# A change to a kernel

A Trainium2 kernel in raw Bass. Each change is traced through the code before it is run; then its result is given, and at the end why.

## The inputs

The reference program's inputs, by name, type and shape:

~~~text
x: float32 [128, 32, 128]
ctx_2048: float32 [128, 257, 256]
mask_BxS2_if0: int32 [128, 257]
L0_xattn_Wq: float32 [128, 1024]
L0_xattn_Wkv: float32 [256, 2048]
L0_xattn_null_kv: float32 [2, 64]
L0_xattn_Wout: float32 [1024, 128]
L0_xattn_ln_scale: float32 [128]
L0_xattn_ln_bias: float32 [128]
L0_attn_Wq: float32 [128, 128]
L0_attn_bq: float32 [128]
L0_attn_Wk: float32 [128, 128]
L0_attn_bk: float32 [128]
L0_attn_Wv: float32 [128, 128]
L0_attn_bv: float32 [128]
L0_attn_Wo: float32 [128, 128]
L0_attn_bo: float32 [128]
L0_attn_temperature: float32 []
L0_attn_landmark_idx: int32 [64]
L0_ffn_w_router: float32 [8, 128]
L0_ffn_w_up: float32 [8, 512, 128]
L0_ffn_b_up: float32 [8, 512]
L0_ffn_w_down: float32 [8, 128, 512]
L0_ffn_b_down: float32 [8, 128]
L1_xattn_W_in: float32 [128, 128]
L1_xattn_b_in: float32 [128]
L1_xattn_g_res: float32 [128]
L1_xattn_g_init: float32 [256]
L1_attn_in_proj_w: float32 [512, 128]
L1_attn_conv_weight: float32 [256, 4]
L1_attn_conv_bias: float32 [256]
L1_attn_A_log: float32 [16]
L1_attn_D: float32 [256]
L1_attn_delta_w: float32 [16, 256]
L1_attn_delta_b: float32 [16]
L1_attn_B_w: float32 [16, 256]
L1_attn_C_w: float32 [16, 256]
L1_attn_out_proj_w: float32 [128, 256]
L1_ffn_scale: float32 [128]
L1_ffn_gate_w: float32 [16, 128]
L1_ffn_gate_b: float32 [16]
L1_ffn_mlp1_w: float32 [16, 256, 128]
L1_ffn_mlp1_b: float32 [16, 256]
L1_ffn_mlp2_w: float32 [16, 128, 128]
L1_ffn_mlp2_b: float32 [16, 128]
L2_xattn_w_qkv: float32 [384, 128]
L2_xattn_w_proj: float32 [128, 128]
L2_xattn_b_proj: float32 [128]
L2_attn_ln1_w: float32 [128]
L2_attn_ln1_b: float32 [128]
L2_attn_ln2_w: float32 [128]
L2_attn_ln2_b: float32 [128]
L2_attn_Wr: float32 [128, 128]
L2_attn_Wk: float32 [128, 128]
L2_attn_Wv: float32 [128, 128]
L2_attn_Wo: float32 [128, 128]
L2_attn_decay: float32 [128]
L2_attn_u: float32 [128]
L2_attn_Wfk: float32 [512, 128]
L2_attn_Wfv: float32 [128, 512]
L2_attn_Wfr: float32 [128, 128]
L2_ffn_in_proj_w: float32 [384, 128]
L2_ffn_in_proj_b: float32 [384]
L2_ffn_out_w: float32 [128, 128]
L2_ffn_out_b: float32 [128]
L2_ffn_ln1_g: float32 [128]
L2_ffn_ln1_b: float32 [128]
L2_ffn_router_w: float32 [8, 128]
L2_ffn_router_b: float32 [8]
L2_ffn_w1: float32 [8, 128, 128]
L2_ffn_b1: float32 [8, 128]
L2_ffn_w2: float32 [8, 128, 128]
L2_ffn_b2: float32 [8, 128]
L2_ffn_ln2_g: float32 [128]
L2_ffn_ln2_b: float32 [128]
L3_xattn_W_in: float32 [128, 128]
L3_xattn_b_in: float32 [128]
L3_xattn_g_res: float32 [128]
L3_xattn_g_init: float32 [256]
L3_attn_W_qkv: float32 [384, 128]
L3_attn_W_out: float32 [128, 128]
L3_attn_b_out: float32 [128]
L3_attn_rel_emb: float32 [257, 16]
L3_ffn_W1: float32 [512, 128]
L3_ffn_b1: float32 [512]
L3_ffn_W2: float32 [128, 512]
L3_ffn_b2: float32 [128]
~~~

## The kernel

This version passes the check below. Parts that the changes do not touch are left out, as marked.

~~~python
from contextlib import ExitStack
import numpy as np
import concourse.bass as bass
from concourse import mybir
ALU = mybir.AluOpType
ACT = mybir.ActivationFunctionType
F32 = mybir.dt.float32
I32 = mybir.dt.int32
AX = mybir.AxisListType.X
ds = bass.ds
B, S, D = 128, 32, 128
TOK = B * S
P = 128
TILES = TOK // P
BT = P // S
CHUNK = 512
TC = CHUNK // P
CHUNKS = TOK // CHUNK
BC = CHUNK // S
KEYS = 257
C = 256
H16 = 16
DH = 8
EPS = 1e-5
LOG_TINY = -87.33654
LOG_PASS = -1e-3
PATCH_DECAY = float(-np.expm1(LOG_PASS))
PATCH_GAIN = float(np.exp(LOG_PASS))
class Chain:
    def __init__(self, eng, sem, base=0, per=None):
        self.eng, self.sem, self.base, self.per, self.n = eng, sem, base, per, 0
    def __call__(self, ins):
        self.n += 1
        ins.then_inc(self.sem, 1)
        self.eng.wait_ge(self.sem, self.base + self.n)
    def done(self):
        assert self.per is None or self.n == self.per, f"chain {self.sem} has {self.n} links, not {self.per}"
class Core:
    def __init__(self, nc, ctx, args):
        self.nc, self.ctx, self.a = nc, ctx, args
        self.sems = []
    def sem(self, name):
        self.sems.append(self.nc.alloc_semaphore(name=name))
        return self.sems[-1]
# ... lines 45 to 58 left out
def buffers(nc, ctx):
    def sb(name, shape, dt=F32):
        return ctx.enter_context(nc.sbuf_tensor(name, list(shape), dt))
    def ps(name, shape):
        return ctx.enter_context(nc.psum_tensor(name, list(shape), F32))
    return sb, ps
def bcast(ap, axis, n):
    ap = ap.unsqueeze(axis)
    shape = list(ap.shape)
    shape[axis] = n
    return ap.broadcast_to(shape)
# ... lines 70 to 72 left out
    ctx = Stage(k)
# ... lines 74 to 76 left out
        sb, ps = buffers(nc, ctx)
# ... lines 78 to 80 left out
        sums = sb(f"{name}_sums", [P, TILES])
# ... lines 82 to 89 left out
        rows = sb(f"{name}_rows", [P, 2, D])
        xn = sb(f"{name}_xn", [P, BANKS, TC, D])
        psT = ps(f"{name}_psT", [P, BANKS, CHUNK])
        loaded = k.sem(f"{name}_loaded")
        warmed = k.sem(f"{name}_warmed")
        stats_done = k.sem(f"{name}_stats_done")
        link = k.sem(f"{name}_link")
# ... lines 97 to 106 left out
        stored = [k.sem(f"{name}_stored{c}") for c in range(CHUNKS)]
# ... lines 108 to 114 left out
        rstd, scale = rs[:, 0], rs[:, 1 if twice else 0]
# ... lines 116 to 128 left out
            def _(sp):
                if by_rows:
                    sp.dma_start(rows[:, 0, :], k.a[gain].unsqueeze(0).broadcast_to([P, D])).then_inc(loaded, 16)
                    sp.dma_start(rows[:, 1, :], k.a[bias].unsqueeze(0).broadcast_to([P, D])).then_inc(loaded, 16)
                elif gain:
                    sp.dma_start(cols[:, 0:1], k.a[gain].unsqueeze(1)).then_inc(loaded, 16)
                    if bias:
                        sp.dma_start(cols[:, 1:2], k.a[bias].unsqueeze(1)).then_inc(loaded, 16)
                if fetch:
                    fetch(sp)
# ... lines 139 to 323 left out
                def _(pe):
                    for c in range(CHUNKS):
                        if whole:
                            pe.wait_ge(finished, c + 1)
                        else:
                            pe.wait_ge(applied[c], TC)
                        if c >= BANKS:
                            pe.wait_ge(stored[c - BANKS], 1)
                        for t in range(TC):
                            mm = pe.transpose(psT[:, c % BANKS, t * P:(t + 1) * P], rows_out(c)[:, t], k.ident[:])
                        mm.then_inc(turned, 1)
# ... lines 335 to 343 left out
def mixture(k, norm, name, E, UT, dest, kind, wr, br, wu, bu, wd, bd):
    nc = k.nc
    ctx = Stage(k)
# ... lines 347 to 354 left out
    with ctx:
        sb, ps = buffers(nc, ctx)
# ... lines 357 to 379 left out
        loaded = k.sem(f"{name}_loaded")
# ... lines 381 to 409 left out
        mixed = k.sem(f"{name}_mixed")
        link = k.sem(f"{name}_link")
# ... lines 412 to 414 left out
        with nc.Block() as block:
# ... lines 416 to 474 left out
            def _(act):
                if not swiglu:
                    act.sem_inc(act_done, ACT_FREE)
                act.wait_ge(loaded, LOADS * 16)
                with act.Fori(0, CHUNKS // 2) as i:
                    for b in range(2):
# ... lines 481 to 483 left out
                        for n in range(N):
                            if swiglu:
                                act.wait_ge(clamp_done, c * N + n + 1 + BANKS)
                                act.wait_ge(act_done, c * N + n + 1)
                                act.activation(sig[:, n % 2, :], clamped[:, n % 2, :], ACT.Sigmoid,
                                               scale=1.702).then_inc(sigmoid_done, 1)
                            else:
                                act.wait_ge(up_done, c * N + n + 1)
                                act.wait_ge(down_done, c * E + n // UT + 1)
                                act.activation(hT[:, n % SLOTS, :], psH[:, n % BANKS, :], ACT.Gelu,
                                               bias=b_up[:, n:n + 1]).then_inc(act_done, 1)
            @block.vector
            def _(v):
                v.sem_inc(mixed, YB)
                if swiglu:
                    v.sem_inc(clamp_done, BANKS)
                v.wait_ge(loaded, LOADS * 16)
                with v.Fori(0, CHUNKS // 2) as i:
                    for b in range(2):
# ... lines 503 to 513 left out
                        v.tensor_tensor(lg[:], lg[:], bcast(mx[:], 2, E), ALU.subtract).then_inc(shifted, 1)
# ... lines 515 to 541 left out
                        for e in range(E + LAG):
# ... lines 543 to 548 left out
                            for t in range(TC):
                                at = dest[:, ds(c * CHUNK + t * P, P)]
                                mix = v.scalar_tensor_tensor(
                                    out=at, in0=psY[:, e % YB, t * P:(t + 1) * P],
                                    scalar=by[:, b, t, e:e + 1], in1=at, op0=ALU.mult, op1=ALU.add)
                            mix.then_inc(mixed, 1)
                            v.wait_ge(mixed, c * E + e + 1 + YB)
                            if e == 1:
                                v.wait_ge(weights_turned, c + 1)
                                v.tensor_copy(wtT[:], psR[0:E, :]).then_inc(weightsT_ready, 1)
                            if e == 3:
                                v.wait_ge(bias_summed, c + 1)
# ... lines 561 to 696 stand in the diff
        sb, ps = buffers(nc, ctx)
        w = sb(f"{name}_w", [P, D])
        b_row = sb(f"{name}_b_row", [P, D])
        g_row = sb(f"{name}_g_row", [P, D])
# ... lines 701 to 708 stand in the diff
        psP = ps(f"{name}_psP", [P, 2, CHUNK])
        xs_ready = k.sem(f"{name}_xs_ready")
        projected = k.sem(f"{name}_projected")
# ... lines 712 to 715 left out
        FREE = 2
        with nc.Block() as block:
            @block.scalar
            def _(act):
                act.sem_inc(xs_ready, FREE)
                with act.Fori(0, CHUNKS // 2) as i:
                    for b in range(2):
                        c = i * 2 + b
                        act.wait_ge(projected, c + 1)
                        act.activation(xs[:, b, :], k.XT[:, ds(c * CHUNK, CHUNK)], ACT.Copy).then_inc(xs_ready, 1)
            @block.tensor
            def _(pe):
                pe.sem_inc(projected, FREE)
                pe.wait_ge(loaded, 48)
                with pe.Fori(0, CHUNKS // 2) as i:
                    for b in range(2):
                        c = i * 2 + b
                        pe.wait_ge(xs_ready, c + 1 + FREE)
                        pe.wait_ge(added, c + 1)
                        for t in range(TC):
                            mm = pe.matmul(psP[:, b, t * P:(t + 1) * P], xs[:, b, t * P:(t + 1) * P], w[:],
                                           start=True, stop=True)
                        mm.then_inc(projected, 1)
# ... lines 739 to 744 stand in the diff
                        g.wait_ge(added, c + 1)
                        at = k.DR[:, ds(c * CHUNK, CHUNK)].rearrange("p (t d) -> p t d", t=TC)
                        g.tensor_tensor(patch[:, b], at, bcast(g_row[:], 1, TC), ALU.mult).then_inc(scaled, 1)
                        g.wait_ge(scaled, c + 1)
                        g.tensor_tensor(patch[:, b], patch[:, b], bcast(b_row[:], 1, TC),
                                        ALU.add).then_inc(patch_ready, 1)
            @block.vector
            def _(v):
                v.sem_inc(added, FREE)
                with v.Fori(0, CHUNKS // 2) as i:
                    for b in range(2):
                        c = i * 2 + b
                        v.wait_ge(patch_ready, c + 1)
                        v.wait_ge(projected, c + 1 + FREE)
                        rows = patch[:, b].rearrange("p t d -> p (t d)")
                        v.tensor_tensor(rows, rows, psP[:, b], ALU.add).then_inc(summed, 1)
                        v.wait_ge(summed, c + 1)
                        at = k.X[:, ds(c * CHUNK, CHUNK)]
                        v.tensor_tensor(at, at, rows, ALU.add).then_inc(added, 1)
def layer1_attn(k):
    nc = k.nc
    ctx = Stage(k)
    G = 4
    HALVES = CHUNKS // G
    with ctx:
        sb, ps = buffers(nc, ctx)
# ... lines 771 to 779 left out
        ones = sb("m_ones", [P, P])
# ... lines 781 to 792 left out
        loaded = k.sem("m_loaded")
        def fetch(sp):
# ... lines 795 to 801 left out
        ones_set = k.sem("m_ones_set")
# ... lines 803 to 817 left out
        spread = k.sem("m_spread")
# ... lines 819 to 821 left out
        link = k.sem("m_link")
        conv_link = k.sem("m_conv_link")
        gate_link = k.sem("m_gate_link")
        with nc.Block() as block:
            @block.gpsimd
            def _(g):
                g.memset(ones[:], 1.0).then_inc(ones_set, 1)
# ... lines 829 to 890 left out
            def _(act):
# ... lines 892 to 908 left out
                def decay(h):
# ... lines 910 to 1004 left out
def network(k, norm, name, wu, bu, wd, bd=None, wg=None, ternary=False):
    nc = k.nc
    N = 4
    ctx = Stage(k)
    with ctx:
        sb, ps = buffers(nc, ctx)
# ... lines 1011 to 1023 left out
        loaded = k.sem(f"{name}_loaded")
        def fetch(sp):
# ... lines 1026 to 1036 left out
        psG = ps(f"{name}_psG", [P, 2, CHUNK])
        mean_set = k.sem(f"{name}_mean_set")
        sums_ready = k.sem(f"{name}_sums_ready")
        sums_spread = k.sem(f"{name}_sums_spread")
        weights_ready = k.sem(f"{name}_weights_ready")
        link = k.sem(f"{name}_link")
# ... lines 1043 to 1051 left out
        FREE = 2
        LOADS = 2 + (bu is not None) + (bd is not None) + (wg is not None)
        gated = wg is not None
        with nc.Block() as block:
            @block.gpsimd
            def _(g):
                if ternary:
                    g.memset(mean[:], 1.0 / (N * P * D)).then_inc(mean_set, 1)
                if gated:
                    with g.Fori(0, CHUNKS // 2) as i:
                        for b in range(2):
                            c = i * 2 + b
                            g.wait_ge(down_done, c + 1)
                            for n in range(N):
                                g.wait_ge(relu_done, c * N + n + 1)
                                g.tensor_tensor(hT[:, b, n], relu[:, n], relu[:, n],
                                                ALU.mult).then_inc(hidden_ready, 1)
            @block.tensor
            def _(pe):
                pe.sem_inc(down_done, FREE)
                pe.wait_ge(loaded, LOADS * 16)
                if ternary:
                    pe.wait_ge(mean_set, 1)
                    pe.wait_ge(sums_ready, 2)
                    pe.matmul(psG[:, 0, 0:2], mean[:], rowsum[:], start=True, stop=True).then_inc(sums_spread, 1)
# ... lines 1077 to 1098 left out
            def _(act):
                act.wait_ge(loaded, LOADS * 16)
                with act.Fori(0, CHUNKS // 2) as i:
                    for b in range(2):
                        c = i * 2 + b
                        act.wait_ge(down_done, c + 1)
                        act.activation(xs[:, b], k.XT[:, ds(c * CHUNK, CHUNK)], ACT.Copy).then_inc(xs_ready, 1)
                        for n in range(N):
# ... lines 1107 to 1109 left out
                            act.activation(relu[:, n] if gated else hT[:, b, n], psH[:, n], ACT.Relu,
                                           bias=b_up[:, n:n + 1] if bu else 0.0).then_inc(relu_done, 1)
                        if gated:
                            act.wait_ge(gate_in, c + 1)
                            act.wait_ge(added, c + 1)
                            act.activation(gate[:, b], psG[:, b], ACT.Sigmoid).then_inc(gate_ready, 1)
            @block.vector
            def _(v):
                ln = Chain(v, link)
                if ternary:
                    v.wait_ge(loaded, LOADS * 16)
                    for j, w in enumerate((w_up, w_down)):
# ... lines 1122 to 1124 left out
                        v.tensor_reduce(rowsum[:, j:j + 1], low[:], AX, ALU.add).then_inc(sums_ready, 1)
                        v.wait_ge(sums_ready, j + 1)
# ... lines 1127 to 1129 left out
                    for j, w in enumerate((w_up, w_down)):
# ... lines 1131 to 1134 left out
                        v.tensor_tensor(flat, flat, low[:], ALU.subtract).then_inc(weights_ready, 1)
                        v.wait_ge(weights_ready, j + 1)
                v.sem_inc(added, FREE)
                with v.Fori(0, CHUNKS // 2) as i:
                    for b in range(2):
                        c = i * 2 + b
                        v.wait_ge(down_done, c + 1 + FREE)
                        at = k.X[:, ds(c * CHUNK, CHUNK)]
# ... lines 1143 to 1147 left out
                        else:
                            rows = gate[:, b].rearrange("p (t d) -> p t d", t=TC)
                            v.tensor_tensor(rows, psY[:, b].rearrange("p (t d) -> p t d", t=TC),
                                            bcast(b_row[:], 1, TC), ALU.add).then_inc(scaled, 1)
                            v.wait_ge(scaled, c + 1)
                            v.tensor_tensor(at, at, gate[:, b], ALU.add).then_inc(added, 1)
# ... lines 1154 to 1161 stand in the diff
    nc = k.nc
    ctx = Stage(k)
    WAY = 2 * BC
    with ctx:
        sb, ps = buffers(nc, ctx)
        w_rkv = sb("r_w_rkv", [P, 3, D])
        w_out = sb("r_w_out", [P, D])
        decay = sb("r_decay", [P, 1])
# ... lines 1170 to 1193 left out
        mixed = sb("r_mixed", [P, 2, CHUNK])
        loaded = k.sem("r_loaded")
        def fetch(sp):
            sp.dma_start(w_rkv[:], k.a["L2_attn_w_rkv"]).then_inc(loaded, 16)
            sp.dma_start(w_out[:], k.a["L2_attn_w_out"]).then_inc(loaded, 16)
            sp.dma_start(decay[:], k.a["L2_attn_decay"].unsqueeze(1)).then_inc(loaded, 16)
# ... lines 1200 to 1420 left out
def layer3_attn(k):
    nc = k.nc
    ctx = Stage(k)
    G = 4
    V = DH + 1
    W = TC * G * S
    with ctx:
        sb, ps = buffers(nc, ctx)
# ... lines 1429 to 1432 left out
        bias = sb("a_bias", [P, G, G * S])
# ... lines 1434 to 1446 left out
        loaded = k.sem("a_loaded")
# ... lines 1448 to 1470 left out
        ones_set = k.sem("a_ones_set")
# ... lines 1472 to 1640 left out
    ctx = Stage(k)
    with ctx:
        sb, ps = buffers(nc, ctx)
# ... lines 1644 to 1646 left out
        rows = sb(f"{name}_rows", [P, 2, TC, D])
        psP = ps(f"{name}_psP", [P, 2, CHUNK])
        loaded = k.sem(f"{name}_loaded")
# ... lines 1650 to 1653 left out
        FREE = 2
        with nc.Block() as block:
            @block.sync
            def _(sp):
                sp.dma_start(w[:], k.a[w_name]).then_inc(loaded, 16)
                sp.dma_start(b_row[:], k.a[b_name].partition_broadcast(P)).then_inc(loaded, 16)
            @block.scalar
            def _(act):
                with act.Fori(0, CHUNKS // 2) as i:
                    for b in range(2):
                        c = i * 2 + b
                        act.wait_ge(projected, c + 1)
                        act.activation(xs[:, b, :], k.XT[:, ds(c * CHUNK, CHUNK)], ACT.Copy).then_inc(xs_ready, 1)
            @block.tensor
            def _(pe):
                pe.sem_inc(projected, FREE)
                pe.wait_ge(loaded, 32)
                with pe.Fori(0, CHUNKS // 2) as i:
                    for b in range(2):
                        c = i * 2 + b
                        pe.wait_ge(xs_ready, c + 1)
                        pe.wait_ge(added, c + 1)
                        for t in range(TC):
                            mm = pe.matmul(psP[:, b, t * P:(t + 1) * P], xs[:, b, t * P:(t + 1) * P], w[:],
                                           start=True, stop=True)
                        mm.then_inc(projected, 1)
# ... lines 1680 to 1694 left out
    ctx = Stage(k)
# ... lines 1696 to 1699 left out
        sb, ps = buffers(nc, ctx)
# ... lines 1701 to 1716 left out
        loaded = k.sem("b_loaded")
# ... lines 1718 to 1747 left out
        stored = k.sem("b_stored")
# ... lines 1749 to 1927 left out
def layer2_xattn(k):
    nc = k.nc
    ctx = Stage(k)
# ... lines 1931 to 1936 left out
    SC = 4
    Q_AT, K_AT, OUT_AT = 9, 10, 3
    with ctx:
        sb, ps = buffers(nc, ctx)
# ... lines 1941 to 1960 left out
        loaded = k.sem("x_loaded")
# ... lines 1962 to 1992 left out
        picked = k.sem("x_picked")
# ... lines 1994 to 1998 left out
        with nc.Block() as block:
# ... lines 2000 to 2173 left out
            def _(act):
# ... lines 2175 to 2203 left out
                def exponentials(n, b, rows, first):
                    for r in rows:
# ... lines 2206 to 2208 left out
                        act.activation(sc[:, b % SC, r], psS[:, r, 0:NK], ACT.Exp, bias=mx[:, b % 2, r:r + 1],
                                       accum_out=sm[:, b % SC, r:r + 1]).then_inc(exp_done, 1)
# ... lines 2211 to 2237 left out
            def _(v):
# ... lines 2239 to 2259 left out
                def pick(n, c, first):
                    q, j = c // G, c % G
                    v.wait_ge(context_done, n + 1)
                    if not (first and c == 0):
                        v.wait_ge(picked, n)
                    v.nop(nofuse=True)
                    v.tensor_tensor(om[:], psO[:].rearrange("p (q i) -> p q i", q=G),
                                    bcast(own_head[:], 2, S), ALU.mult).then_inc(masked, 1)
                    v.wait_ge(masked, n + 1)
                    v.tensor_reduce(ot[:, q % 2, j * S:(j + 1) * S], om[:].rearrange("p q i -> p i q"),
                                    AX, ALU.add).then_inc(picked, 1)
# ... lines 2271 to 2301 left out
                copy(B - 2, BC - 2, False)
                pick(B - 3, BC - 3, False)
                copy(B - 1, BC - 1, False)
                pick(B - 2, BC - 2, False)
                pick(B - 1, BC - 1, False)
                add(CHUNKS, NG - 1)
def layer0_attn(k):
    nc = k.nc
    G = 4
    V = DH + 1
    REG = 1e-6
    NL = 64
    k_dram = nc.dram_tensor("l_k_dram", (TILES, P, G, G * S), F32).ap()
# ... lines 2315 to 2320 stand in the diff
        A = sb("l_A", [P, S, H16, S])
        kernel_matrices(k, q_dram, k_dram, A, r_dram)
        read = {"w_out": sb("y_w_out", [P, D]),
# ... lines 2324 to 2326 left out
        loaded = k.sem("y_loaded")
        pt_loaded = [k.sem(f"y_pt{n}_loaded") for n in range(2)]
        def fetch(sp):
            sp.dma_start(read["w_out"][:], k.a["L0_attn_WoT"]).then_inc(loaded, 16)
            sp.dma_start(read["own_batch"][:], k.a["own_batch"]).then_inc(loaded, 16)
            sp.dma_start(read["b_row"][:], k.a["L0_attn_bo"].partition_broadcast(P)).then_inc(loaded, 16)
# ... lines 2333 to 2339 stand in the diff
    return m // 8 * 64 + m % 8 * 4 + i // 4 * 32 + i % 4
def kernel_matrices(k, q_dram, k_dram, A, r_dram):
    nc = k.nc
    G = 4
    V = DH + 1
    ctx = Stage(k)
    with ctx:
        sb, ps = buffers(nc, ctx)
# ... lines 2348 to 2366 left out
        loaded = k.sem("l_loaded")
        def fetch(sp):
# ... lines 2369 to 2371 left out
            sp.dma_start(b_tok[:], k.a["L0_attn_b_tok"].partition_broadcast(P)).then_inc(loaded, 16)
            sp.dma_start(temp[:], k.a["L0_attn_temperature"].partition_broadcast(P)).then_inc(loaded, 16)
# ... lines 2374 to 2384 left out
        squared = k.sem("l_squared")
# ... lines 2386 to 2397 left out
        k_stored = [k.sem(f"l_k{n}_stored") for n in range(2)]
        k_placed = k.sem("l_k_placed")
        r_stored = [k.sem(f"l_r{t}_stored") for t in range(TC)]
# ... lines 2401 to 2403 left out
        with nc.Block() as block:
# ... lines 2405 to 2502 left out
            def _(act):
# ... lines 2504 to 2509 left out
                def left(i, m):
                    if i:
                        act.wait_ge(scores_done, (i - 1) * 2 * G + (m + 1) * G)
                    for f in range(m * 2, m * 2 + 2):
                        act.wait_ge(in_done, i * 4 + f + 1)
                        for low in (0, 2 * S):
                            x = act.activation(lk[low:low + S, f], psA[low:low + S, f % 2], ACT.Identity,
                                               scale=-2.0, bias=b_kq2[low:low + S, f:f + 1])
                        x.then_inc(in_read, 1)
                def squares(i):
                    act.wait_ge(tok_read, (i + 1) * TC)
                    if i:
                        act.wait_ge(norm_ready, i)
                    act.activation(sq[:], tok[:, :, 0:2 * D], ACT.Square).then_inc(squared, 1)
# ... lines 2524 to 2527 left out
                def right_sides(i):
                    for t in range(TC):
                        if i:
                            act.wait_ge(r_stored[t], i * 16)
                        for half in range(2):
                            act.wait_ge(right_done[half], i * TC + t + 1)
                            act.activation(rb[:, t, :, half * 8:half * 8 + 8].rearrange("p b h d -> p h b d"),
                                           psR[0:S, half, 0:8 * G * V].rearrange("p (h b d) -> p h b d", h=8, b=G),
                                           ACT.Copy).then_inc(right_read[half], 1)
# ... lines 2537 to 2579 left out
            def _(v):
# ... lines 2581 to 2595 left out
                def tokens(i):
                    if i:
                        v.wait_ge(vm_ready, i)
                        v.wait_ge(squared, i)
# ... lines 2600 to 2602 left out
                def norms(i):
                    v.wait_ge(squared, i + 1)
                    v.tensor_reduce(norm[:].rearrange("p t m h -> p t (m h)"),
                                    sq[:].rearrange("p t (h d) -> p t h d", d=DH), AX, ALU.add).then_inc(norm_ready, 1)
# ... lines 2607 to 2632 left out
                for i in range(CHUNKS):
# ... lines 2634 to 2637 left out
                        right_operand(i + 1)
                    turn_queries(i)
# ... lines 2640 to 2646 stand in the diff
    PART = 8
    ctx = Stage(k)
    with ctx:
        sb, ps = buffers(nc, ctx)
# ... lines 2651 to 2654 left out
        idx_i = sb("s_idx_i", [P, NL], I32)
        idx = sb("s_idx", [P, NL])
        wrap = sb("s_wrap", [P, NL])
        pos = sb("s_pos", [P, S])
        hit = sb("s_hit", [P, S, NL])
        cnt = sb("s_cnt", [P, S])
        land = sb("s_land", [P, S])
        land_i = sb("s_land_i", [P, S], I32)
        any_f = sb("s_any_f", [P, S // RUN])
# ... lines 2664 to 2669 stand in the diff
        solved = k.sem("s_solved")
        stored = k.sem("s_stored")
        with nc.Block() as block:
            @block.sync
            def _(sp):
# ... lines 2675 to 2689 stand in the diff
                ln(v.tensor_tensor(idx[:], idx[:], wrap[:], ALU.add))
                ln(v.tensor_scalar(idx[:], idx[:], 0.0, float(S - 1), ALU.max, ALU.min))
                ln(v.tensor_tensor(hit[:], bcast(idx[:], 1, S), bcast(pos[:], 2, NL), ALU.is_equal))
                ln(v.tensor_reduce(cnt[:], hit[:], AX, ALU.add))
# ... lines 2694 to 2696 left out
                ln(v.tensor_scalar(diag[:], diag[:], REG, None, ALU.mult))
                ln(v.tensor_copy(land_i[:], land[:]))
                ln(v.tensor_reduce(any_f[:], land[:].rearrange("p (m n) -> p m n", n=RUN), AX, ALU.max))
                ln(v.tensor_copy(any_i[:], any_f[:]))
                v.wait_ge(rr_loaded, 16)
                def eliminate(n):
# ... lines 2703 to 2716 left out
                    for lo in range(n + 1, S, 2 * PART):
# ... lines 2718 to 2721 left out
                        ln(v.tensor_tensor(rr[:, lo:hi], rr[:, lo:hi], part, ALU.subtract))
                def substitute(n):
                    for lo in range(0, n, 2 * PART):
                        hi = min(n, lo + 2 * PART)
                        part = tmp_r[:, 0:hi - lo]
                        ln(v.tensor_tensor(part, bcast(A[:, lo:hi, :, n], 3, V), bcast(rr[:, n], 1, hi - lo), ALU.mult))
                        ln(v.tensor_tensor(rr[:, lo:hi], rr[:, lo:hi], part, ALU.subtract))
                def guarded(flag, steps):
# ... lines 2730 to 2732 left out
                    with v.Else():
                        v.sem_inc(link, ln.n - before)
                        v.wait_ge(link, ln.n)
# ... lines 2736 to 2743 stand in the diff
                v.tensor_tensor(rr[:], rr[:], bcast(bcast(land[:], 2, H16), 3, V), ALU.mult).then_inc(solved, 1)
def landmark_read(k, q_dram, y_dram, read, loaded, pt_loaded):
    nc = k.nc
    G = 4
    V = DH + 1
    ctx = Stage(k)
    with ctx:
        sb, ps = buffers(nc, ctx)
# ... lines 2752 to 2757 left out
        rows = sb("y_rows", [P, TC, D])
        psO = ps("y_psO", [P, 2, 2, CHUNK])
        psP = ps("y_psP", [P, 2, CHUNK])
        y_loaded = [k.sem(f"y_y{t}_loaded") for t in range(TC)]
# ... lines 2762 to 2767 left out
        link = k.sem("y_link")
        with nc.Block() as block:
            @block.sync
            def _(sp):
                def load(i, t):
                    sp.dma_start(yy[:, t:t + 1].rearrange("p t h d -> p t (h d)"),
                                 y_dram.rearrange("b j c -> (b j) c").rearrange("(t p) c -> p t c", p=P)
                                 [:, ds(i * TC + t, 1)]).then_inc(y_loaded[t], 16)
# ... lines 2776 to 2788 left out
            def _(g):
                g.wait_ge(loaded, 48)
                for i in range(CHUNKS):
                    for t in range(TC):
                        g.wait_ge(y_loaded[t], (i + 1) * 16)
                        if i:
                            g.wait_ge(context_done, (i - 1) * TC + t + 1)
                        g.tensor_tensor(ym[:, t], bcast(yy[:, t], 2, G), bcast(bcast(own_batch[:], 1, H16), 3, V),
                                        ALU.mult).then_inc(ym_ready, 1)
            @block.tensor
            def _(pe):
                pe.wait_ge(loaded, 48)
                def contexts(i):
# ... lines 2802 to 2804 left out
                    for t in range(TC):
                        pe.wait_ge(ym_ready, i * TC + t + 1)
                        at = t % 2 * G * G * V
                        rows = psO[:, i % 2, t // 2, at:at + G * G * V].rearrange("p (b q d) -> p q b d", b=G, q=G)
# ... lines 2809 to 2857 left out
    ctx = Stage(k)
# ... lines 2859 to 2861 left out
        sb, ps = buffers(nc, ctx)
# ... lines 2863 to 2872 left out
def context_weights(k, w, w256_dram, nv_dram):
    nc = k.nc
    DK = 64
    ctx = Stage(k)
    with ctx:
        sb, ps = buffers(nc, ctx)
# ... lines 2879 to 2886 left out
        loaded = k.sem("d_loaded")
        def fetch(sp):
# ... lines 2889 to 2897 left out
        stored = k.sem("d_stored")
# ... lines 2899 to 2902 left out
            def _(sp):
                sp.wait_ge(taken, W_AT)
                for b in range(BT):
                    sp.dma_start(nv_dram[:, b].rearrange("q r d -> r q d").unsqueeze(0),
                                 nrow[:].rearrange("o (r q d) -> o r q d", r=4, d=D)).then_inc(stored, 16)
                sp.wait_ge(taken, END)
                sp.dma_start(w256_dram.rearrange("q b r d -> b r q d"),
                             w256[:].rearrange("b (r q d) -> b r q d", r=4, d=D)).then_inc(stored, 16)
                sp.wait_ge(stored, (BT + 1) * 16)
# ... lines 2912 to 2974 left out
    ctx = Stage(k)
    with ctx:
        sb, ps = buffers(nc, ctx)
# ... lines 2978 to 3090 left out
                def spread(m, s, fresh):
                    g.wait_ge(z_turned, m + 1)
                    if not fresh:
                        g.wait_ge(out_done, m - 1)
                    g.nop(nofuse=True)
                    g.tensor_tensor(lz[:, s], bcast(zt[:, s], 1, BT), bcast(own[:], 2, S), ALU.mult)\
                        .then_inc(lz_ready, 1)
# ... lines 3098 to 3330 left out
    ctx = ExitStack()
    with ctx:
        k = Core(nc, ctx, args)
        def sb(name, shape, dt=F32):
            return ctx.enter_context(nc.sbuf_tensor(name, list(shape), dt))
        k.X = sb("X", [P, TOK])
        k.XT = sb("XT", [P, TOK])
# ... lines 3338 to 3342 left out
            def _(sp):
                sp.dma_start(k.X[:].rearrange("p (t d) -> p t d", t=TILES),
                             args["x"].rearrange("(t p) d -> p t d", p=P)).then_inc(x_in, 16)
                sp.dma_start(k.ident[:], args["ident"]).then_inc(x_in, 16)
                sp.wait_ge(x_in, 32)
# ... lines 3348 to 3351 left out
                    k.DR = sb("DR", [P, TOK])
# ... lines 3353 to 3355 left out
            def _(sp):
                sp.dma_start(out.rearrange("(t p) d -> p t d", p=P),
                             k.X[:].rearrange("p (t d) -> p t d", t=TILES)).then_inc(x_out, 16)
                sp.wait_ge(x_out, 16)
# ... lines 3360 to 3365 left out
    ctx = Stage(k)
# ... lines 3367 to 3373 left out
        sb, ps = buffers(nc, ctx)
# ... lines 3375 to 3397 left out
        loaded = k.sem("g_loaded")
# ... lines 3399 to 3429 left out
        link = k.sem("g_link")
# ... lines 3431 to 3692 left out
    part = np.arange(P)
# ... lines 3694 to 3714 left out
~~~

## The check

Each version is built for the chip and then run in the instruction-level simulator with its race detector on. The run must end, and the outputs must be finite and agree with the reference within bounds. A version can fail by a data race, a semaphore race, a deadlock, NaN or inf, wrong values, a read of memory that it has not written, or a refusal by the build. The simulator fills memory that was never written with NaN and refuses most reads of bytes that still belong to an earlier tile.

## Change 1, to the kernel above

~~~diff
--- before.py
+++ after.py
@@ -561,136 +561,7 @@
                                 at = dest[:, ds(c * CHUNK, CHUNK)]
                                 v.tensor_tensor(at, psB[:], at, ALU.add).then_inc(bias_added, 1)
                                 v.wait_ge(bias_added, c + 1)
-def depool(k):
-    nc = k.nc
-    ctx = Stage(k)
-    with ctx:
-        sb, ps = buffers(nc, ctx)
-        lens_i = sb("dp_lens_i", [P, KEYS], I32)
-        lens = sb("dp_lens", [P, KEYS])
-        ones = sb("dp_ones", [P, KEYS])
-        sums = sb("dp_sums", [P, KEYS])
-        wrap = sb("dp_wrap", [P, KEYS])
-        hits = sb("dp_hits", [P, S, KEYS])
-        pos = sb("dp_pos", [P, S])
-        slot = sb("dp_slot", [P, 1])
-        part = sb("dp_part", [P, 1])
-        bound = sb("dp_bound", [P, S])
-        count = sb("dp_count", [P, S])
-        plug = sb("dp_plug", [P, S])
-        plug_all = sb("dp_plug_all", [P, TOK])
-        onehot = sb("dp_onehot", [P, TOK])
-        patch = sb("dp_patch", [P, TILES, C])
-        square = sb("dp_square", [P, 2, C])
-        sumsq = sb("dp_sumsq", [P, TILES])
-        expo = sb("dp_expo", [P, TILES])
-        rms = sb("dp_rms", [P, TILES])
-        hp = sb("dp_hp", [P, TILES * D])
-        decay = sb("dp_decay", [P, P])
-        mix = sb("dp_mix", [P, 2, CHUNK])
-        psG = ps("dp_psG", [P, 2, CHUNK])
-        psD = ps("dp_psD", [P, 2, CHUNK])
-        loaded = k.sem("dp_loaded")
-        patch_loaded = k.sem("dp_patch_loaded")
-        ones_set = k.sem("dp_ones_set")
-        link = k.sem("dp_link")
-        plug_ready = k.sem("dp_plug_ready")
-        plug_stored = k.sem("dp_plug_stored")
-        plug_spread = k.sem("dp_plug_spread")
-        onehot_ready = k.sem("dp_onehot_ready")
-        squared = k.sem("dp_squared")
-        meansq_ready = k.sem("dp_meansq_ready")
-        rms_ready = k.sem("dp_rms_ready")
-        hp_ready = k.sem("dp_hp_ready")
-        mixed = k.sem("dp_mixed")
-        mix_copied = k.sem("dp_mix_copied")
-        picked = k.sem("dp_picked")
-        stored = k.sem("dp_stored")
-        scratch = nc.dram_tensor("dp_plug_dram", (B, S), F32).ap()
-        FREE = 2
-        with nc.Block() as block:
-            @block.sync
-            def _(sp):
-                sp.dma_start(lens_i[:], k.a["mask_BxS2_if0"]).then_inc(loaded, 16)
-                sp.dma_start(pos[:], k.a["pos"].partition_broadcast(P)).then_inc(loaded, 16)
-                sp.dma_start(slot[:], k.a["slot"]).then_inc(loaded, 16)
-                sp.dma_start(part[:], k.a["part"]).then_inc(loaded, 16)
-                sp.dma_start(decay[:], k.a["decay"]).then_inc(loaded, 16)
-                for q in range(BT):
-                    sp.dma_start(patch[q * S:(q + 1) * S],
-                                 k.a["ctx"][q:B:BT, 0:S, :].rearrange("t p c -> p t c")).then_inc(patch_loaded, 16)
-                sp.wait_ge(plug_ready, 1)
-                sp.dma_start(scratch, plug[:]).then_inc(plug_stored, 16)
-                sp.wait_ge(plug_stored, 16)
-                sp.dma_start(plug_all[:], scratch.rearrange("b l -> (b l)").partition_broadcast(P))\
-                    .then_inc(plug_spread, 16)
-            @block.gpsimd
-            def _(g):
-                g.memset(ones[:], 1.0).then_inc(ones_set, 1)
-                g.memset(expo[:], -0.5).then_inc(ones_set, 1)
-                g.wait_ge(ones_set, 2)
-                g.wait_ge(meansq_ready, 1)
-                g.tensor_tensor(rms[:], sumsq[:], expo[:], ALU.pow).then_inc(rms_ready, 1)
-            @block.scalar
-            def _(act):
-                act.wait_ge(patch_loaded, 16 * BT)
-                for t in range(TILES):
-                    if t >= 2:
-                        act.wait_ge(squared, t - 1)
-                    act.activation(square[:, t % 2], patch[:, t], ACT.Square,
-                                   accum_out=sumsq[:, t:t + 1]).then_inc(squared, 1)
-                act.sem_inc(mix_copied, FREE)
-                act.sem_inc(stored, FREE)
-                with act.Fori(0, CHUNKS // 2) as i:
-                    for b in range(2):
-                        c = i * 2 + b
-                        act.wait_ge(mixed, c + 1)
-                        act.wait_ge(picked, c + 1)
-                        act.activation(mix[:, b], psG[:, b], ACT.Copy).then_inc(mix_copied, 1)
-                        act.wait_ge(picked, c + 1 + FREE)
-                        act.activation(k.DR[:, ds(c * CHUNK, CHUNK)], psD[:, b], ACT.Copy).then_inc(stored, 1)
-            @block.vector
-            def _(v):
-                ln = Chain(v, link)
-                v.wait_ge(loaded, 16 * 5)
-                v.wait_ge(ones_set, 2)
-                ln(v.tensor_copy(lens[:], lens_i[:]))
-                ln(v.tensor_tensor_scan(sums[:], ones[:], lens[:], 0.0, ALU.mult, ALU.add))
-                ln(v.tensor_scalar(sums[:], sums[:], 1.0, None, ALU.subtract))
-                ln(v.tensor_scalar(wrap[:], sums[:], 0.0, float(S), ALU.is_lt, ALU.mult))
-                ln(v.tensor_tensor(sums[:], sums[:], wrap[:], ALU.add))
-                ln(v.tensor_tensor(hits[:], bcast(sums[:], 1, S), bcast(pos[:], 2, KEYS), ALU.is_equal))
-                ln(v.tensor_reduce(bound[:], hits[:], AX, ALU.max))
-                ln(v.tensor_tensor_scan(count[:], ones[:, 0:S], bound[:], 0.0, ALU.mult, ALU.add))
-                ln(v.tensor_scalar(count[:], count[:], 1.0, 0.0, ALU.subtract, ALU.max))
-                v.tensor_scalar(plug[:], count[:], slot[:, 0:1], None, ALU.add).then_inc(plug_ready, 1)
-                v.wait_ge(squared, TILES)
-                v.tensor_scalar(sumsq[:], sumsq[:], 1.0 / C, EPS, ALU.mult, ALU.add).then_inc(meansq_ready, 1)
-                v.wait_ge(rms_ready, 1)
-                ln(v.tensor_scalar(rms[:], rms[:], PATCH_GAIN, None, ALU.mult))
-                for t in range(TILES):
-                    v.tensor_scalar(hp[:, t * D:(t + 1) * D], patch[:, t, 0:D], rms[:, t:t + 1], None,
-                                    ALU.mult).then_inc(hp_ready, 1)
-                v.wait_ge(plug_spread, 16)
-                v.tensor_scalar(onehot[:], plug_all[:], part[:, 0:1], None, ALU.is_equal).then_inc(onehot_ready, 1)
-            @block.tensor
-            def _(pe):
-                pe.wait_ge(onehot_ready, 1)
-                pe.wait_ge(hp_ready, TILES)
-                pe.sem_inc(picked, FREE)
-                with pe.Fori(0, CHUNKS // 2) as i:
-                    for b in range(2):
-                        c = i * 2 + b
-                        pe.wait_ge(mix_copied, c + 1)
-                        pe.matmul(psG[:, b], decay[:], onehot[:, ds(c * CHUNK, CHUNK)],
-                                  start=True, stop=True).then_inc(mixed, 1)
-                        pe.wait_ge(mix_copied, c + 1 + FREE)
-                        pe.wait_ge(stored, c + 1)
-                        for t in range(TC):
-                            mm = pe.matmul(psD[:, b, t * P:(t + 1) * P], mix[:, b, t * P:(t + 1) * P],
-                                           hp[:, ds(c * CHUNK + t * P, P)], start=True, stop=True)
-                        mm.then_inc(picked, 1)
-def depooled(k, name, prefix):
+def depooled(k, name, prefix, rows_dram=None):
     nc = k.nc
     ctx = Stage(k)
     with ctx:
@@ -701,8 +572,11 @@
         xs = sb(f"{name}_xs", [P, 2, CHUNK])
         patch = sb(f"{name}_patch", [P, 2, TC, D])
         loaded = k.sem(f"{name}_loaded")
+        rows_loaded = k.sem(f"{name}_rows_loaded")
         def fetch(sp):
             sp.dma_start(w[:], k.a[f"{prefix}_wT"]).then_inc(loaded, 16)
+            if rows_dram is not None:
+                sp.dma_start(k.DR[:], rows_dram).then_inc(rows_loaded, 16)
             sp.dma_start(b_row[:], k.a[f"{prefix}_b_in"].partition_broadcast(P)).then_inc(loaded, 16)
             sp.dma_start(g_row[:], k.a[f"{prefix}_g_init"][0:D].partition_broadcast(P)).then_inc(loaded, 16)
         normalise(k, f"{name}n", k.X, gain=f"{prefix}_g_res", twice=True, fetch=fetch)
@@ -739,6 +613,8 @@
             @block.gpsimd
             def _(g):
                 g.wait_ge(loaded, 48)
+                if rows_dram is not None:
+                    g.wait_ge(rows_loaded, 16)
                 with g.Fori(0, CHUNKS // 2) as i:
                     for b in range(2):
                         c = i * 2 + b
@@ -1154,8 +1030,7 @@
 def layer3_ffn(k):
     network(k, dict(name="n3f", src=k.X), "f3", "L3_ffn_wu", "L3_ffn_bu", "L3_ffn_wd", bd="L3_ffn_b2", ternary=True)
 def layer1_xattn(k):
-    depool(k)
-    depooled(k, "d1", "L1_xattn")
+    depooled(k, "d1", "L1_xattn", k.dr_dram)
 def layer3_xattn(k):
     depooled(k, "d3", "L3_xattn")
 def layer2_attn(k):
@@ -2315,6 +2190,7 @@
     r_dram = nc.dram_tensor("l_r_dram", (B, S, H16 * V), F32).ap()
     y_dram = nc.dram_tensor("l_y_dram", (B, S, H16 * V), F32).ap()
     q_dram = nc.dram_tensor("l_q_dram", (CHUNKS, P, G * CHUNK), F32).ap()
+    k.dr_dram = nc.dram_tensor("dp_rows_dram", (P, TOK), F32).ap()
     ctx = Stage(k)
     with ctx:
         sb, _ = buffers(nc, ctx)
@@ -2333,7 +2209,7 @@
             for n in range(2):
                 sp.dma_start(read["pt"][:, n].rearrange("p r t q i -> p (r t q i)"), q_dram[n])\
                     .then_inc(pt_loaded[n], 16)
-        landmark_solve(k, A, r_dram, y_dram, REG, NL, fetch)
+        landmark_solve(k, A, r_dram, y_dram, k.dr_dram, REG, NL, fetch)
         landmark_read(k, q_dram, y_dram, read, loaded, pt_loaded)
 def home(b):
     i, m = divmod(b, BC)
@@ -2640,7 +2516,7 @@
                     if more:
                         tokens(i + 1)
                         norms(i + 1)
-def landmark_solve(k, A, r_dram, y_dram, REG, NL, fetch):
+def landmark_solve(k, A, r_dram, y_dram, dr_dram, REG, NL, fetch):
     nc = k.nc
     V = DH + 1
     RUN = 4
@@ -2664,6 +2540,49 @@
         any_i = sb("s_any_i", [P, S // RUN], I32)
         diag = sb("s_diag", [P, S])
         piv = sb("s_piv", [P, H16])
+        lens_i = sb("dp_lens_i", [P, KEYS], I32)
+        lens = sb("dp_lens", [P, KEYS])
+        ones = sb("dp_ones", [P, KEYS])
+        sums = sb("dp_sums", [P, KEYS])
+        away = sb("dp_away", [P, 4, KEYS])
+        near = sb("dp_near", [P, 2, KEYS])
+        bound = sb("dp_bound", [P, S])
+        plug = sb("dp_plug", [P, S])
+        slot = sb("dp_slot", [P, 1])
+        part = sb("dp_part", [P, 1])
+        decay = sb("dp_decay", [P, P])
+        patch = sb("dp_patch", [P, 2, TC, C])
+        square = sb("dp_square", [P, 2, C])
+        sumsq = sb("dp_sumsq", [P, TILES])
+        expo = sb("dp_expo", [P, TILES])
+        rms = sb("dp_rms", [P, TILES])
+        picks = sb("dp_picks", [P, 2, CHUNK])
+        mix = sb("dp_mix", [P, 2, CHUNK])
+        rows = sb("dp_rows", [P, 2, CHUNK])
+        hp = k.XT
+        psG = ps("dp_psG", [P, 2, CHUNK])
+        psD = ps("dp_psD", [P, 2, CHUNK])
+        dp_loaded = k.sem("dp_loaded")
+        patch_loaded = [k.sem(f"dp_patch{n}_loaded") for n in range(2)]
+        ones_set = k.sem("dp_ones_set")
+        sums_ready = k.sem("dp_sums_ready")
+        away_ready = k.sem("dp_away_ready")
+        near_done = k.sem("dp_near_done")
+        plug_ready = k.sem("dp_plug_ready")
+        plug_stored = k.sem("dp_plug_stored")
+        plug_spread = [k.sem(f"dp_plug{n}_spread") for n in range(2)]
+        squared = k.sem("dp_squared")
+        meansq_ready = k.sem("dp_meansq_ready")
+        rms_ready = k.sem("dp_rms_ready")
+        hp_ready = k.sem("dp_hp_ready")
+        apart = k.sem("dp_apart")
+        onehot_ready = k.sem("dp_onehot_ready")
+        mixed = k.sem("dp_mixed")
+        mix_copied = k.sem("dp_mix_copied")
+        picked = k.sem("dp_picked")
+        rows_ready = k.sem("dp_rows_ready")
+        rows_stored = [k.sem(f"dp_rows{n}_stored") for n in range(2)]
+        plug_dram = nc.dram_tensor("dp_plug_dram", (B, S), F32).ap()
         loaded = k.sem("s_loaded")
         rr_loaded = k.sem("s_rr_loaded")
         link = k.sem("s_link")
@@ -2675,15 +2594,152 @@
                 sp.dma_start(idx_i[:], k.a["L0_attn_landmark_idx"].partition_broadcast(P)).then_inc(loaded, 16)
                 sp.dma_start(pos[:], k.a["pos"].partition_broadcast(P)).then_inc(loaded, 16)
                 sp.dma_start(rr[:].rearrange("p i h d -> p i (h d)"), r_dram).then_inc(rr_loaded, 16)
+                sp.dma_start(lens_i[:], k.a["mask_BxS2_if0"]).then_inc(dp_loaded, 16)
+                sp.dma_start(slot[:], k.a["slot"]).then_inc(dp_loaded, 16)
+                sp.dma_start(part[:], k.a["part"]).then_inc(dp_loaded, 16)
+                sp.dma_start(decay[:], k.a["decay"]).then_inc(dp_loaded, 16)
+                def patches(c):
+                    for q in range(BT):
+                        sp.dma_start(patch[q * S:(q + 1) * S, c % 2],
+                                     k.a["ctx"][c * BC + q:(c + 1) * BC:BT, 0:S, :].rearrange("t p c -> p t c"))\
+                            .then_inc(patch_loaded[c % 2], 16)
+                def spread(c):
+                    sp.dma_start(picks[:, c % 2], plug_dram.rearrange("b l -> (b l)")[c * CHUNK:(c + 1) * CHUNK]
+                                 .partition_broadcast(P)).then_inc(plug_spread[c % 2], 16)
+                patches(0)
+                patches(1)
                 fetch(sp)
+                for c in range(2, CHUNKS):
+                    sp.wait_ge(hp_ready, (c - 1) * TC)
+                    patches(c)
+                sp.wait_ge(plug_ready, 1)
+                sp.dma_start(plug_dram, plug[:]).then_inc(plug_stored, 16)
+                sp.wait_ge(plug_stored, 16)
+                spread(0)
+                spread(1)
+                for c in range(CHUNKS):
+                    sp.wait_ge(rows_ready, c + 1)
+                    sp.dma_start(dr_dram[:, c * CHUNK:(c + 1) * CHUNK], rows[:, c % 2]).then_inc(rows_stored[c % 2], 16)
+                    if c + 2 < CHUNKS:
+                        spread(c + 2)
                 sp.wait_ge(solved, 1)
                 for b in range(0, B, 8):
                     at = home(b)
                     sp.dma_start(y_dram[b:b + 8], rr[at:at + 29:4].rearrange("p i h d -> p i (h d)")).then_inc(stored, 16)
                 sp.wait_ge(stored, 16 * (B // 8))
+                for n in range(2):
+                    sp.wait_ge(rows_stored[n], 16 * (CHUNKS // 2))
+            @block.gpsimd
+            def _(g):
+                g.memset(ones[:], 1.0).then_inc(ones_set, 1)
+                g.memset(expo[:], -0.5).then_inc(ones_set, 1)
+                g.wait_ge(ones_set, 2)
+                for c in range(CHUNKS):
+                    tiles = slice(c * TC, (c + 1) * TC)
+                    g.wait_ge(squared, (c + 1) * TC)
+                    g.tensor_scalar(sumsq[:, tiles], sumsq[:, tiles], 1.0 / C / PATCH_GAIN ** 2, EPS / PATCH_GAIN ** 2,
+                                    ALU.mult, ALU.add).then_inc(meansq_ready, 1)
+                    g.wait_ge(meansq_ready, c + 1)
+                    g.tensor_tensor(rms[:, tiles], sumsq[:, tiles], expo[:, tiles], ALU.pow).then_inc(rms_ready, 1)
+            @block.scalar
+            def _(act):
+                def squares(c):
+                    act.wait_ge(patch_loaded[c % 2], (c // 2 + 1) * 16 * BT)
+                    for t in range(TC):
+                        n = c * TC + t
+                        if n >= 2:
+                            act.wait_ge(squared, n - 1)
+                        act.activation(square[:, n % 2], patch[:, c % 2, t], ACT.Square,
+                                       accum_out=sumsq[:, n:n + 1]).then_inc(squared, 1)
+                def rows_of_patches(c):
+                    act.wait_ge(rms_ready, c + 1)
+                    for t in range(TC):
+                        n = c * TC + t
+                        act.activation(hp[:, n * D:(n + 1) * D], patch[:, c % 2, t, 0:D], ACT.Copy,
+                                       scale=rms[:, n:n + 1]).then_inc(hp_ready, 1)
+                def distance(l):
+                    if l >= 4:
+                        act.wait_ge(near_done, l - 3)
+                    act.activation(away[:, l % 4], sums[:], ACT.Abs, scale=-1.0, bias=pos[:, l:l + 1])\
+                        .then_inc(away_ready, 1)
+                def hits(l):
+                    act.wait_ge(away_ready, l + 1)
+                    if l >= 2:
+                        act.wait_ge(near_done, l - 1)
+                    act.activation(near[:, l % 2], away[:, l % 4], ACT.Relu, scale=-1.0, bias=ones[:, 0:1],
+                                   accum_out=bound[:, l:l + 1]).then_inc(near_done, 1)
+                def onehot(c):
+                    act.wait_ge(plug_spread[c % 2], (c // 2 + 1) * 16)
+                    act.activation(picks[:, c % 2], picks[:, c % 2], ACT.Abs, scale=-1.0, bias=part[:, 0:1])\
+                        .then_inc(apart, 1)
+                    act.wait_ge(apart, c + 1)
+                    act.activation(picks[:, c % 2], picks[:, c % 2], ACT.Relu, scale=-1.0, bias=ones[:, 0:1])\
+                        .then_inc(onehot_ready, 1)
+                def copy_mix(c):
+                    act.wait_ge(mixed, c + 1)
+                    if c >= 2:
+                        act.wait_ge(picked, c - 1)
+                    act.activation(mix[:, c % 2], psG[:, c % 2], ACT.Copy).then_inc(mix_copied, 1)
+                def copy_rows(c):
+                    act.wait_ge(picked, c + 1)
+                    if c >= 2:
+                        act.wait_ge(rows_stored[c % 2], c // 2 * 16)
+                    act.activation(rows[:, c % 2], psD[:, c % 2], ACT.Copy).then_inc(rows_ready, 1)
+                act.wait_ge(ones_set, 2)
+                act.wait_ge(sums_ready, 1)
+                act.wait_ge(loaded, 32)
+                for l in range(S + 2):
+                    if l < S:
+                        distance(l)
+                    if l >= 2:
+                        hits(l - 2)
+                squares(0)
+                for c in range(1, CHUNKS):
+                    squares(c)
+                    rows_of_patches(c - 1)
+                rows_of_patches(CHUNKS - 1)
+                act.wait_ge(dp_loaded, 16 * 4)
+                onehot(0)
+                for c in range(CHUNKS):
+                    if c + 1 < CHUNKS:
+                        onehot(c + 1)
+                    copy_mix(c)
+                    if c:
+                        copy_rows(c - 1)
+                copy_rows(CHUNKS - 1)
+            @block.tensor
+            def _(pe):
+                pe.wait_ge(dp_loaded, 16 * 4)
+                pe.wait_ge(hp_ready, TILES)
+                def mixture_of(c):
+                    pe.wait_ge(onehot_ready, c + 1)
+                    if c >= 2:
+                        pe.wait_ge(mix_copied, c - 1)
+                    pe.matmul(psG[:, c % 2], decay[:], picks[:, c % 2], start=True, stop=True).then_inc(mixed, 1)
+                def pick(c):
+                    pe.wait_ge(mix_copied, c + 1)
+                    if c >= 2:
+                        pe.wait_ge(rows_ready, c - 1)
+                    for t in range(TC):
+                        mm = pe.matmul(psD[:, c % 2, t * P:(t + 1) * P], mix[:, c % 2, t * P:(t + 1) * P],
+                                       hp[:, (c * TC + t) * P:(c * TC + t + 1) * P], start=True, stop=True)
+                    mm.then_inc(picked, 1)
+                mixture_of(0)
+                for c in range(CHUNKS):
+                    if c + 1 < CHUNKS:
+                        mixture_of(c + 1)
+                    pick(c)
             @block.vector
             def _(v):
                 ln = Chain(v, link)
+                v.wait_ge(dp_loaded, 16 * 4)
+                v.wait_ge(ones_set, 2)
+                ln(v.tensor_copy(lens[:], lens_i[:]))
+                ln(v.tensor_tensor_scan(sums[:], ones[:], lens[:], 0.0, ALU.mult, ALU.add))
+                ln(v.tensor_scalar(sums[:], sums[:], 1.0, None, ALU.subtract))
+                ln(v.tensor_scalar(lens[:], sums[:], 0.0, float(S), ALU.is_lt, ALU.mult))
+                ln(v.tensor_tensor(sums[:], sums[:], lens[:], ALU.add))
+                v.sem_inc(sums_ready, 1)
                 v.wait_ge(loaded, 32)
                 ln(v.tensor_copy(idx[:], idx_i[:]))
                 ln(v.tensor_scalar(wrap[:], idx[:], 0.0, float(S), ALU.is_lt, ALU.mult))
@@ -2736,8 +2792,16 @@
                 def run(step, tokens):
                     for n in tokens:
                         guarded(land_i[0:1, n:n + 1], lambda: step(n))
+                def plugs():
+                    v.wait_ge(near_done, S)
+                    ln(v.tensor_scalar(bound[:], bound[:], 1.0, None, ALU.min))
+                    ln(v.tensor_tensor_scan(plug[:], ones[:, 0:S], bound[:], 0.0, ALU.mult, ALU.add))
+                    ln(v.tensor_scalar(plug[:], plug[:], 1.0, 0.0, ALU.subtract, ALU.max))
+                    v.tensor_scalar(plug[:], plug[:], slot[:, 0:1], None, ALU.add).then_inc(plug_ready, 1)
                 for m in range(S // RUN):
                     guarded(any_i[0:1, m:m + 1], lambda: run(eliminate, range(m * RUN, (m + 1) * RUN)))
+                    if m == 0:
+                        plugs()
                 for m in range(S // RUN - 1, -1, -1):
                     guarded(any_i[0:1, m:m + 1],
                             lambda: run(substitute, range((m + 1) * RUN - 1, max(m * RUN, 1) - 1, -1)))
~~~

### Trace

1. The diff, hunk by hunk.
- `depool` goes, with its buffers, PSUM pair and semaphores.
- `depooled` gains `rows_dram`, semaphore `rows_loaded`, and a DMA into `k.DR`.
- Its gpsimd block gains `g.wait_ge(rows_loaded, 16)`.
- `layer1_xattn` passes `k.dr_dram`; `layer0_attn` creates that (P, TOK) DRAM tensor and passes it on.
- `landmark_solve` gains the `dp_` buffers, `hp = k.XT`, four PSUM banks (`psG`, `psD`) and semaphores.
- Its sync queue gains loads, `patches`, `spread`, row stores and final waits; gpsimd, scalar and tensor blocks are added.
- Its vector block gains the `sums` prologue and `plugs()` after m = 0.

2. Constants: TILES = 32, BT = 4, TC = 4, CHUNKS = 8, BC = 16. In `patches(c)`, `ctx[c * BC + q:(c + 1) * BC:BT]` gives batches 16c+q+4t for t = 0..3. Tile n = 4c+t holds batches 4n+q, which is the same set. Each call adds 4 × 16 = 64 to `patch_loaded[c % 2]`, and the wait is `(c // 2 + 1) * 16 * BT`: 64 for c = 0, 128 for c = 2, 256 for c = 6. The counts match, and each wait takes the full increment, as the Trainium skill's DMA page requires.

3. Does a reload of `patch` overtake its readers? For c = 2, SP waits `hp_ready` at 4, reached when `rows_of_patches(0)` completes; that follows `rms_ready` 1, which follows `squared` 4, so both readers of slot 0 are done. For c = 7 the wait is 24, which means chunks 0 to 5 are finished. Does this loop stall? ACT's order is `squares(0)`, `squares(1)`, `rows_of_patches(0)`, `squares(2)`. `patches(2)` needs 4, supplied before `squares(2)`. At the last trip `squares(7)` needs `patches(7)`, which needs 24, supplied by `rows_of_patches(5)`; that precedes `squares(7)`. The loop is live.

4. The gpsimd statistics. `ones_set` reaches 2 after both memsets. For each c, `squared` at 4(c+1) covers the four accumulator outputs; `tensor_scalar` writes the slice, `meansq_ready` c+1 is waited for, and `pow` reads it. All operands are SBUF, which GpSimd may access. The value is ((mean square + EPS) / GAIN²)^-0.5 = GAIN × the inverse root, so the former separate PATCH_GAIN multiply is folded in.

5. The hit counts. The vector prologue waits `dp_loaded` 64 for four DMAs and `ones_set` 2, and every chain link waits before `sem_inc(sums_ready, 1)`. ACT waits for `sums_ready`, `ones_set` and `loaded` 32, so `sums`, `ones` and `pos` are written. `distance(4)` reuses `away` slot 0 after `near_done` 1, which `hits(0)` gives; ACT runs `hits(0)` at loop l = 2, earlier than l = 4. `hits(2)` waits `near_done` 1. At l = 31, `distance` needs 28, and `hits(28)` at l = 30 has already given 29. Relu(1 − |pos − sum|) summed over the keys counts equal integers, and `min` with 1 makes it a flag. `plugs()` waits `near_done` 32 before it reads `bound`. This part ends properly.

6. Is `hp = k.XT` safe? The rows go into a buffer whose former content belongs to earlier stages. The later readers visible in the diff take `q_dram` and `y_dram`. Whether the left-out part of `landmark_read` reads `k.XT` is not printed, so nothing is charged here. PE waits `hp_ready` 32 before any matmul.

7. The plug round trip. SP waits `plug_ready` 1, stores `plug`, waits `plug_stored` 16, then issues `spread(0)` and `spread(1)`. `plug_spread[0]` and `plug_spread[1]` each reach 16. The DRAM read follows the store's full increment.

8. The chunk pipeline joins three queues. Does ACT's order agree with SP's? SP runs `sp.wait_ge(rows_ready, c + 1)`, the store of `rows`, then `spread(c + 2)`. Hence `spread(2)` is issued only after `rows_ready` is at least 1. ACT runs `onehot(0)`, then per c: `onehot(c + 1)`, `copy_mix(c)`, and `if c: copy_rows(c - 1)`.

9. Trip by trip on ACT. `onehot(0)` waits `plug_spread[0]` 16: met. c = 0: `onehot(1)` waits `plug_spread[1]` 16: met. `copy_mix(0)` waits `mixed` 1, given by PE's `mixture_of(0)`; `copy_rows` is skipped since c is 0. c = 1: `onehot(2)` executes `act.wait_ge(plug_spread[0], (2 // 2 + 1) * 16)`, that is 32. Only `spread(2)` can add the second 16.

10. Who frees `spread(2)`? SP is in its loop at c = 0, at `rows_ready` 1. The only increment of `rows_ready` is in `copy_rows`, and `copy_rows(0)` stands in ACT's c = 1 trip behind `onehot(2)` and `copy_mix(1)`. `rows_ready` is therefore 0 and stays there.

11. Could something else release it? PE may do `mixture_of(1)` and `pick(0)`, after which `picked` is 1, but nothing on PE touches `plug_spread` or `rows_ready`. The two initial `spread` calls are one too few for a lookahead of one on top of a copy that lags by one: at c = 1 three chunks (0, 1, 2) are wanted at once. There is no `sem_inc` credit on `rows_ready` or `plug_spread`. The cycle is ACT waiting on SP's `spread(2)`, and SP waiting on ACT's `copy_rows(0)`.

12. Remaining places. `psG` slot reuse waits `mix_copied` c−1 and `psD` waits `rows_ready` c−1; both order the two engines on those banks. `picks` is overwritten by `spread(c + 2)` after `rows_ready` c+1, which follows `picked` and `mixed` for c. In `depooled`, `rows_loaded` 16 guards the gpsimd read of `k.DR`; layer 3 gets None and skips both sides. About 34 KiB of SBUF is added per partition; the remaining buffers are partly left out, so the total cannot be formed.

13. Weighing: no race or bad value is found ahead of the stall, and the cycle in steps 9 and 10 does not depend on timing, since each of the two waits sits ahead of the other's only source in program order. A refusal over space is possible but unsupported. The forecast is a deadlock between the scalar and sync queues at chunk 2.

Verdict before the run: it deadlocks (chance of passing: 3 in 100).

### Result

The version deadlocked.

~~~text
DeadlockException: Deadlock detected!
simulate(): machine quiescent with 11 timeline(s) still parked — deadlock:
  Core 0: SP waits for ACT, ACT waits for SP.
  The program has branches, so an instruction said to be still to come may never run.
  Core 0: SP is stuck at I-6933 (DMACopy, kernel.py:2622): dp_rows_ready (Sem125) is 0 and must be >= 1. ACT I-7298 (Activation, kernel.py:2687) would add 1, but comes 3 instructions after I-7292, where ACT is stuck; 7 more instructions would add to it.
  Core 0: ACT is stuck at I-7292 (Activation, kernel.py:2673): dp_plug0_spread (Sem114) is 16 and must be >= 32. SP I-6934 (DMACopy, kernel.py:2607) would add 16, but comes 1 instruction after I-6933, where SP is stuck; 2 more instructions would add to it.
  Core 0: PL is stuck at I-9115 (EventSemaphore, just before kernel.py:56): barrier_Pool_Activation_PE_DVE_SP_gather (Sem96) is 1 and must be >= 4. SP I-9112 (Drain, just afte
~~~

## Trying a fix

Steps 9 to 11 found this: ACT's `dp_plug0_spread` at 16 of 32 is the wait of `onehot(2)`, and SP's `dp_rows_ready` at 0 of 1 needs `copy_rows(0)`. Running `copy_rows(c - 1)` ahead of `onehot(c + 1)` on ACT breaks the cycle.

~~~diff
--- before.py
+++ after.py
@@ -2702,9 +2702,9 @@
                 onehot(0)
                 for c in range(CHUNKS):
+                    if c:
+                        copy_rows(c - 1)
                     if c + 1 < CHUNKS:
                         onehot(c + 1)
                     copy_mix(c)
-                    if c:
-                        copy_rows(c - 1)
                 copy_rows(CHUNKS - 1)
             @block.tensor
~~~

At c = 1, `copy_rows(0)` needs `picked` 1; PE reaches `pick(0)` after `mixture_of(1)`, whose `onehot_ready` 2 came in the trip before, as did `mix_copied` 1. SP then stores and issues `spread(2)`, and later chunks repeat this. Increments and slot waits are unchanged, so the counts still match. The remaining risks are a fault that the stall hid, in the `k.XT` reuse or the new load of `k.DR`, and left-out code; they look small. Chance of passing: 88 in 100.

The patched version passed the check.

The pass confirms that the new order on ACT ends the run with values within bounds; it was not run on a chip. It cures the fault, since ACT's increment of `rows_ready`, which SP needs before it issues `spread(2)`, now precedes ACT's wait for `spread(2)`. It gives up the chance that `copy_mix(c)` and `onehot(c + 1)` run before `pick(c - 1)` ends. Another place is SP's loop: wait for `mixed` at c + 1 and issue `spread(c + 2)` ahead of the `rows_ready` wait.

## Why change 1 failed

Two in-order queues stop for good when each waits for an increment that stands behind the other's wait. The rule follows from the code, and a chip would hang as well (not run); the Trainium skill's page on hangs names an unsatisfiable set of semaphore waits as a cause. Before the change, `depool` loaded `plug_all` once and built `onehot` for all tokens ahead of the chunk loop, so no refill depended on a copy inside it.

The trace in hindsight. Steps 8 to 10 decided it.

Step 11 has one false phrase: "nothing on PE touches `plug_spread` or `rows_ready`". `pick(c)` waits on `rows_ready` through `pe.wait_ge(rows_ready, c - 1)` from c = 2. PE increments neither semaphore, so the conclusion stands. Its count of two initial `spread` calls as "one too few" holds for ACT's and SP's orders in the failing version, not in general: the patched version keeps two opening calls and two `picks` slots, and runs `copy_rows(c - 1)` first.

Step 6 left open whether `landmark_read` reads `k.XT` in left-out lines, and step 12 could form no SBUF total. The program was built and simulated, and the patched version keeps the same buffers and `hp = k.XT`; the space question is settled, and the pass shows no `k.XT` fault in the simulator. Step 12's "About 34 KiB" is slightly high: the printed buffers add 33,968 bytes per partition, about 33 KiB; nothing rests on it.

To carry over. When a software pipeline over several queues looks one chunk ahead on the consumer and copies out one chunk late, run its first three trips by hand. One cure is to run the copy that releases a refill before the step that waits for that refill. Another is to issue the refill after the buffer's own last reader (here the matmul that increments `mixed`, for `picks`) and ahead of the wait for the late copy. The general test is that no increment stands behind a wait that needs it, directly or through another queue.
